# A change to a kernel

A Trainium2 kernel in raw Bass. Each change is traced through the code before it is run; then its result is given, and at the end why.

## The inputs

From the reference program:

~~~python
kernel_name = 'mk_sandwich_d1_jaxref_r8_8c529c'
~~~

The reference program's inputs, by name, type and shape:

~~~text
L0_attn_queries: float32 [8, 512, 128]
L0_attn_keys: float32 [1, 512, 128]
L0_attn_values: float32 [1, 512, 128]
L0_attn_Wq_w: float32 [128, 128]
L0_attn_Wq_b: float32 [128]
L0_attn_Wk_w: float32 [128, 128]
L0_attn_Wk_b: float32 [128]
L0_attn_Wv_w: float32 [128, 128]
L0_attn_Wv_b: float32 [128]
L0_ffn_in_proj_w: float32 [384, 128]
L0_ffn_in_proj_b: float32 [384]
L0_ffn_out_proj_w: float32 [128, 128]
L0_ffn_out_proj_b: float32 [128]
L0_ffn_ln1_g: float32 [128]
L0_ffn_ln1_b: float32 [128]
L0_ffn_ln2_g: float32 [128]
L0_ffn_ln2_b: float32 [128]
L0_ffn_wg: float32 [128, 8]
L0_ffn_w1: float32 [8, 128, 512]
L0_ffn_b1: float32 [8, 512]
L0_ffn_w2: float32 [8, 512, 128]
L0_ffn_b2: float32 [8, 128]
~~~

## The kernel

This version passes the check below. Parts that the changes do not touch are left out, as marked.

~~~python
import math
import numpy as np
P = 128
D = 128
B = 8
S = 512
G = S // P
NH, DH = 16, 8
NH2, HD2 = 4, 32
E, FF = 8, 512
E2 = E // 2
FC = FF // P
CAP = B * S // E
T = G * B
QB = 4
NQ = NH * B // QB
TC = S // P
PAIR = 2
BL = QB // PAIR
HALF = P // 2
PARTS = 3
PRODUCTS = [(0, 0), (1, 0), (2, 0), (0, 1), (1, 1), (0, 2)]
KROWS = DH * len(PRODUCTS)
SHIFT_ROW = KROWS
KALL = KROWS + PARTS
KPAD = 96
EPS = 1e-5
IT = NH // PAIR
NT = P // 16
QPG = 2
ACT_WEIGHS, POOL_SUMS = [0, 2, 4, 6], [0, 3, 5, 6]
DVE_WEIGHS = [b for b in range(B) if b not in ACT_WEIGHS]
DVE_SUMS = [b for b in range(B) if b not in POOL_SUMS]
def count(of, g, b):
    return len(of) * g + of.index(b) + 1
def four_back(g, b):
    return (g, b - 4) if b >= 4 else (g - 1, b + 4)
class Chain:
    def __init__(self, engine, sem):
        self.engine, self.sem, self.n = engine, sem, 0
    def done(self, ins):
        ins.then_inc(self.sem, 1)
        self.n += 1
        return ins
    def wait(self):
        self.engine.wait_ge(self.sem, self.n)
def build(nc, x, keys, values, wq, bq, wk, bk, wv, bv, win, bin_, wout, bout,
# ... lines 48 to 51 left out
    ALU, ACT, AX = mybir.AluOpType, mybir.ActivationFunctionType, mybir.AxisListType
    ADD, SUB, MUL, MAX = ALU.add, ALU.subtract, ALU.mult, ALU.max
    with ExitStack() as ctx:
        def sb(name, shape, dt=F32):
            return ctx.enter_context(nc.sbuf_tensor(name, shape, dt))
        def sem(name):
            return ctx.enter_context(nc.semaphore(name))
        q_dram = nc.dram_tensor("q_parts_dram", (PARTS, P, B * S), BF16, kind="Internal").ap()
        k_dram = nc.dram_tensor("k_rows_dram", (NH, KROWS, S), BF16, kind="Internal").ap()
        a_dram = nc.dram_tensor("attended_dram", (B, NH, DH + 1, S), F32, kind="Internal").ap()
        inv_dram = nc.dram_tensor("inverses_dram", (NH // G, S // D, B, D), F32, kind="Internal").ap()
        ps = ctx.enter_context(nc.psum_tensor("ps", [P, 8, 512], F32))
        X = sb("X", [P, G, B, D])
        XN = sb("XN", [P, G, B, D])
        w_in = sb("w_in", [P, 7, D])
        wT = sb("wT", [P, 7, D])
        bias_col = sb("bias_col", [P, 6])
# ... lines 69 to 74 left out
        W = sb("W", [P, E, D])
# ... lines 76 to 81 left out
        ident = sb("ident", [P, P])
# ... lines 83 to 91 left out
        def view(space, lo, dims, dt=F32, parts=P):
            n = int(np.prod(dims))
            words = n if dt == F32 else n // 2
            v = space[0:parts, lo:lo + words]
            if dt != F32:
                v = v.bitcast(dt)
            names = "abcd"[:len(dims)]
            if len(dims) == 1:
                return v
            return v.rearrange(f"p ({' '.join(names)}) -> p {' '.join(names)}", **dict(zip(names[1:], dims[1:])))
        featT = view(space1, 0, [B, S])
        INV = view(space1, 3072, [B, D])
        YT = view(space1, 0, [G, B, P])
        YT_tiles = view(space1, 0, [G, NT, B, 16])
        q_parts = view(space2, 0, [PARTS, B * S], BF16)
        QF, KF, VT = (view(space2, k * 2 * B * P, [2, NT, P]) for k in range(3))
        SE = view(space2, 0, [4, E, D])
        e_sum = view(space2, 4 * E * D, [len(DVE_SUMS), D])
        q_stack = view(space3, 0, [4, BL * S], BF16)
        EX = view(space3, 0, [QPG, 16, P])
# ... lines 112 to 115 left out
        ET = view(space4, 0, [QPG, 16, P])
        qf = [view(space5, 0, [S]), view(space5, S, [S]), view(space6, 0, [S]), view(space6, S, [S])]
        rest = view(space5, 1024, [2, S])
        v_heads = view(space5, 2048, [TC, NH, 32])
        OT = view(space5, 0, [G, B, P])
# ... lines 121 to 124 left out
        A = view(space6, 0, [G, B, D])
        k_rows = view(space7, 0, [2, S], BF16)
        SM = view(space8, 0, [16, P])
# ... lines 128 to 141 left out
        SC = sb("SC", [P, 2 * G, 16, B])
        PC = sb("PC", [P, 2 * G, 16, B])
# ... lines 144 to 159 left out
        s_xn, s_xt, s_xtc = sem("x_normed"), sem("x_turned"), sem("xT_copied")
        s_qp, s_qe, s_qs, s_qst = sem("q_projected"), sem("q_evacuated"), sem("q_split"), [sem("q_stored0"), sem("q_stored1")]
# ... lines 162 to 166 left out
        s_full, s_free = sem("rows_scored"), sem("rows_reduced")
# ... lines 168 to 174 left out
        (s_b1t, s_b1c, s_w1t, s_w1c, s_wu, s_Wc) = (sem(n) for n in
            ("b1_turned", "b1T_copied", "w1_turned", "w1T_copied", "w12_multiplied", "W_copied"))
# ... lines 177 to 190 left out
        UNITS = [[(g, b) for g in gs for b in bs] for bs in (range(0, QB), range(QB, B)) for gs in (range(0, 2), range(2, 4))]
# ... lines 192 to 210 left out
        def norm_invert(dve, ch, k, small):
            dve.wait_ge(s_sd, k + 1)
            ch.done(dve.reciprocal(small[:, 3, :], small[:, 2, :]))
            ch.wait()
        def norm_apply(dve, src, dst, small, which=range(B)):
            for b in which:
                ins = dve.tensor_scalar(dst(b), src(b), small[:, 0, b:b + 1], small[:, 3, b:b + 1], SUB, MUL)
            return ins
        def norm(dve, ch, k, src, dst):
            norm_variance(dve, ch, src, st6, small)
            norm_invert(dve, ch, k, small)
            return norm_apply(dve, src, dst, small)
        def tiles(t, g):
            return lambda b: t[:, g, b, :]
        LAST1, LAST2, NORM4 = G + 1, G + 2, 2 * G + 2
        LN1 = [G] + [G + 2 + g for g in range(1, G)]
        NORM = 8
        def root(act, k, small=small):
            act.wait_ge(s_var, k + 1)
            act.activation(small[:, 2, :], small[:, 2, :], ACT.Sqrt).then_inc(s_sd, 1)
        def project_q(act, b):
            act.wait_ge(s_qp, b + 1)
            if b >= QB:
                act.wait_ge(s_qs, b - QB + 1)
            act.activation(qf[b % QB], ps[:, b % QB, :], ACT.Relu, bias=bias_col[:, 0:1])
            act.activation(q_parts[:, 0, b * S:(b + 1) * S], ps[:, b % QB, :], ACT.Relu,
                           bias=bias_col[:, 0:1]).then_inc(s_qe, 1)
        W1T_BANK, W_BANK, C_BANK = 6, 5, 4
        def turn_b1(pe):
            for c in range(FC):
                mm = pe.transpose(ps[:, C_BANK, c * E:(c + 1) * E], b1_sb[:, c * P:(c + 1) * P], ident[0:E, 0:E])
            mm.then_inc(s_b1t, 1)
        def fold_weights(pe, r):
            pe.wait_ge(s_w12[r], 32)
            def turn_w1(e):
                if e >= 2:
                    pe.wait_ge(s_w1c, e - 1)
                for c in range(FC):
                    mm = pe.transpose(ps[:, W1T_BANK + e % 2, c * P:(c + 1) * P],
                                      w1_sb[r][:, e % E2, c * P:(c + 1) * P], ident[:])
                mm.then_inc(s_w1t, 1)
            turn_w1(E2 * r)
            pe.wait_ge(s_b1c, 1)
            for j in range(E2):
                e = E2 * r + j
                if j + 1 < E2:
                    turn_w1(e + 1)
                pe.wait_ge(s_w1c, e + 1)
                if j == 0 and r:
                    pe.wait_ge(s_Wc, r)
                for c in range(FC):
                    mm = pe.matmul(ps[:, W_BANK, j * D:(j + 1) * D], w1T[:, e % 2, c, :], w2_sb[r][j][:, c, :],
                                   start=(c == 0), stop=(c == FC - 1))
                mm.then_inc(s_wu, 1)
            for c in range(FC):
                for j in range(E2):
                    mm = pe.matmul(ps[32 * j:32 * j + 32, C_BANK, P * (1 + r):P * (2 + r)], b1T[:, c, E2 * r + j, :],
                                   w2_sb[r][j][:, c, :], start=(c == 0), stop=(c == FC - 1))
            mm.then_inc(s_bw, 1)
        def copy_weights(act, r):
            if r == 0:
                act.wait_ge(s_b1t, 1)
                act.wait_ge(s_const, 5)
                act.copy(b1T[:].rearrange("p c e z -> p (c e) z")[:, :, 0:1],
                         ps[:, C_BANK, 0:FC * E].rearrange("p (k o) -> p k o", o=1)).then_inc(s_b1c, 1)
            for e in range(E2 * r, E2 * r + E2):
                act.wait_ge(s_w1t, e + 1)
                if e >= 2:
                    act.wait_ge(s_wu, e - 1)
                act.copy(w1T[:, e % 2], ps[:, W1T_BANK + e % 2, :]).then_inc(s_w1c, 1)
                if e == 5:
                    root(act, 3)
        def copy_folded(act, r):
            act.wait_ge(s_wu, E2 * (r + 1))
            act.copy(W[:, E2 * r:E2 * r + E2].rearrange("p e d -> p (e d)"), ps[:, W_BANK, :]).then_inc(s_Wc, 1)
        def bcast(row, k):
            return row.rearrange("p (o f) -> p o f", o=1).broadcast_to([P, k, D])
        def back_end_sp(sp):
            for g in range(G):
                if g < G - 1:
                    sp.wait_ge(s_y2, g + 1)
                else:
                    sp.wait_ge(s_y2l, 1)
                sp.dma_start(out_tok[g], A[:, g]).then_inc(s_out, 16)
            sp.wait_ge(s_out, 16 * G)
# ... lines 296 to 317 left out
        def pool_divide(pool, ch, g):
            pool.wait_ge(s_al, 64 * (g + 1))
            pool.wait_ge(s_rb, 64 * (g + 1))
            ch.done(pool.tensor_tensor(A[:, g], A[:, g], INV, MUL))
            ch.wait()
            pool.tensor_tensor(A[:, g], A[:, g], XN[:, g], ADD).then_inc(s_r1, 1)
        def pool_residual(pool, ch, g):
            pool.wait_ge(s_st, 2 * g + 1)
            ch.done(pool_norm(pool, ch, A[:, g], A[:, g]))
            ch.wait()
            pool.tensor_tensor(X[:, g], X[:, g], A[:, g], ADD).then_inc(s_r2, 1)
        def pool_input(pool, ch, g):
            pool.wait_ge(s_st, 2 * g + 2)
            pool_norm(pool, ch, X[:, g], A[:, g]).then_inc(s_n2, 1)
            pool.wait_ge(s_n2, g + 1)
            pool.tensor_tensor(XN[:, g], A[:, g], bcast(rows[:, 4, :], B), ADD).then_inc(s_r3, 1)
        def dve_invert(dve, g):
            dve.wait_ge(s_dl, 64 * (g + 1))
            dve.reciprocal(den_sb[:], den_sb[:]).then_inc(s_rc, 1)
        def dve_statistics(dve, ready, g, src, tc):
            if tc == 0:
                dve.wait_ge(ready, g + 1)
            for b in (2 * tc, 2 * tc + 1):
                ins = dve.bn_stats(st6p[:, b, :], src[:, g, b, :])
            if tc == TC - 1:
                ins.then_inc(s_st, 1)
        def back_end_pool(pool, ch):
            def spread(g, half):
                q = QPG * g + half
                pool.wait_ge(s_soft, q + 1)
                if g:
                    pool.wait_ge(s_ext, 2 * q - 2)
                for h in range(NH2):
                    pool.tensor_tensor(
                        EX[:, half, 4 * h:4 * h + 4, :].rearrange("p t (m n) -> p t m n", n=16),
                        PC[:, q, 4 * h:4 * h + 4, :].rearrange("p t (m o) -> p t m o", o=1).broadcast_to([P, 4, B, 16]),
                        same_row[:].rearrange("p (o m n) -> p o m n", o=1, n=16).broadcast_to([P, 4, B, 16]),
                        MUL).then_inc(s_ex, 1)
# ... lines 356 to 365 left out
            pool.wait_ge(s_n2l, 1)
            pool.tensor_tensor(XN[:, G - 1], A[:, G - 1], bcast(rows[:, 4, :], B), ADD).then_inc(s_r3, 1)
            def add_up(g, b):
                if b in DVE_WEIGHS:
# ... lines 370 to 380 left out
            def affine(g):
                pool.wait_ge(s_n4, g + 1)
                ch.done(pool.tensor_tensor(A[:, g], A[:, g], bcast(rows[:, 2, :], B), MUL))
                ch.wait()
                pool.tensor_tensor(A[:, g], A[:, g], bcast(rows[:, 3, :], B), ADD).then_inc(s_aff, 1)
            def last_residual(g):
                pool.wait_ge(s_n5, g + 1)
                pool.tensor_tensor(same(A[:, g]), same(A[:, g]), same(X[:, g]), ADD).then_inc(s_y2, 1)
            def group(g, norm4, norm5):
                for b in POOL_SUMS:
                    add_up(g, b)
                    if b == 5 and norm4 and g < G - 1:
                        affine(g - 1)
                if norm5:
                    last_residual(g - 2)
# ... lines 396 to 400 left out
        EXPERT_BANKS = [4, 6, 2, 0]
        def back_end_pe(pe):
            def turn(src, banks, done):
                for b in range(B):
                    mm = pe.transpose(ps[:, banks + b // 4, (b % 4) * P:(b % 4 + 1) * P], src[:, b, :], ident[:])
                mm.then_inc(done, 1)
            def turn_tokens(g, bank=4):
                if g < G - 1:
                    pe.wait_ge(s_n2, g + 1)
                else:
                    pe.wait_ge(s_n2l, 1)
                turn(A[:, g], bank, s_t)
# ... lines 413 to 426 left out
            def scores2(q):
                g, half = q // QPG, q % QPG
                if q >= 1:
                    pe.wait_ge(s_msk, q)
                for t in range(4):
                    for h in range(NH2):
                        rows_h = slice(HD2 * h, HD2 * h + HD2)
                        mm = pe.matmul(ps[:, h, t * P:(t + 1) * P], QF[rows_h, g % 2, 4 * half + t, :],
                                       KF[rows_h, g % 2, 4 * half + t, :], start=True, stop=True)
                mm.then_inc(s_s2, 1)
            def route(g, bank):
                pe.wait_ge(s_y1c, 2 * g + 2)
                for b in range(B):
                    mm = pe.matmul(ps[:, bank, b * E:(b + 1) * E], YT[:, g, b, :], wg_sb[:], start=True, stop=True)
                mm.then_inc(s_lg, 1)
# ... lines 442 to 491 left out
            def experts(t):
                bank = EXPERT_BANKS[t % 4]
                for half in range(2):
                    pe.matmul(ps[:, bank + half, :], ones_stack[:], c_stack[:, half * 512:half * 512 + 512],
                              start=True, stop=False)
                    mm = pe.matmul(ps[:, bank + half, :], YT[:, t // B, t % B, :],
                                   W[:].rearrange("p e d -> p (e d)")[:, half * 512:half * 512 + 512],
                                   start=False, stop=True)
                mm.then_inc(s_xp, 1)
# ... lines 501 to 515 left out
            pe.matmul(ps[:, 0, 0:T * E], upper[:], mask1[:], start=True, stop=True)
            pe.matmul(ps[:, 1, 0:T * E], all_ones[:], mask1[:], start=True, stop=True).then_inc(s_cnt, 1)
            pe.wait_ge(s_gate, 1)
            for t in range(3, T):
# ... lines 520 to 526 left out
        def back_end_act(act):
            def copy_tokens(g, bank=4):
                act.wait_ge(s_t, g + 1)
                for half in range(2):
                    act.copy(YT_tiles[:, g, :, 4 * half:4 * half + 4, :].rearrange("p t b n -> p b t n"),
                             ps[:, bank + half, :].rearrange("p (b t n) -> p b t n", b=4, n=16)).then_inc(s_yt, 1)
            def project(g, between=None, bank=4):
                for j, dst, first in ((0, QF, bank + 2), (1, KF, bank)):
                    act.wait_ge(s_pj, 3 * g + j + 1)
                    act.activation(same(dst[:, g % 2]), ps[:, first:first + 2, :].rearrange("p a b -> p (a b)"),
                                   ACT.Identity, bias=bias_col[:, 3 + j:4 + j]).then_inc(s_qkv, 1)
                    if j == 0 and between:
                        between()
                act.wait_ge(s_pj, 3 * g + 3)
                act.copy(same(VT[:, g % 2]), ps[:, bank + 2:bank + 4, :].rearrange("p a b -> p (a b)")).then_inc(s_qkv, 1)
            copy_tokens(0)
            copy_tokens(1, 0)
            project(0)
            project(1, bank=0)
            def copy_y1(g, bank):
                act.wait_ge(s_y1t, g + 1)
                for half in range(2):
                    act.copy(same(YT[:, g, 4 * half:4 * half + 4]), ps[:, bank + half, :]).then_inc(s_y1c, 1)
            def copy_logits(g, bank):
                act.wait_ge(s_lg, g + 1)
                act.copy(logits[:, g * B * E:(g + 1) * B * E], ps[:, bank, 0:B * E]).then_inc(s_lgc, 1)
            def softmax_exp(q):
                act.wait_ge(s_sub, q + 1)
                act.activation(PC[:, q].rearrange("p a b -> p (a b)"), SC[:, q].rearrange("p a b -> p (a b)"),
                               ACT.Exp, scale=1.0 / math.sqrt(HD2)).then_inc(s_e2, 1)
# ... lines 557 to 586 left out
            for half in range(2):
                act.wait_ge(s_y1t, G + half)
                act.copy(same(YT[:, G - 1, QB * half:QB * half + QB]), ps[:, half, :]).then_inc(s_y1c, 1)
            copy_logits(G - 1, 0)
            act.wait_ge(s_oh, 1)
# ... lines 592 to 606 left out
            def apply(g, ready, scale, done, which=range(B)):
                act.wait_ge(ready, g + 1)
                for b in which:
                    ins = act.activation(A[:, g, b, :], A[:, g, b, :], ACT.Identity, scale=scale[:, 3, b:b + 1],
                                         bias=scale[:, 4, b:b + 1])
                ins.then_inc(done, 1)
            k4 = lambda g: NORM4 + 2 * g
            k5 = lambda g: NORM4 + 2 * g + 1
            def group(g, norm4, norm5):
                for b in ACT_WEIGHS:
                    weigh(g, b)
                    if b == ACT_WEIGHS[1] and norm5:
                        root(act, k5(g - 2), smallp)
                    if b == ACT_WEIGHS[1] and norm4:
                        root(act, k4(g - 1))
                    if b == ACT_WEIGHS[2] and norm4:
                        apply(g - 1, s_i4, small, s_n4)
                if norm5:
                    apply(g - 2, s_i5, smallp, s_n5)
# ... lines 626 to 635 left out
        def back_end_dve(dve, ch):
            def compact(q):
                dve.wait_ge(s_s2, q + 1)
                dve.tensor_tensor(SM[:], ps[:, 0:4, :].rearrange("p a (t f) -> p (a t) f", f=P),
                                  bcast(same_row[:], 16), MUL).then_inc(s_msk, 1)
                dve.wait_ge(s_msk, q + 1)
                ch.done(dve.tensor_reduce(SC[:, q], SM[:].rearrange("p a (m n) -> p a m n", n=16), AX.X, ADD))
                ch.wait()
                ch.done(dve.tensor_reduce(mx[:, q], SC[:, q], AX.X, MAX))
                ch.wait()
                dve.tensor_tensor(SC[:, q], SC[:, q], mx[:, q].rearrange("p (a o) -> p a o", o=1).broadcast_to([P, 16, B]),
                                  SUB).then_inc(s_sub, 1)
            def normalise(q):
                dve.wait_ge(s_e2, q + 1)
                ch.done(dve.tensor_reduce(sm2[:, q], PC[:, q], AX.X, ADD))
                ch.wait()
                ch.done(dve.reciprocal(sm2[:, q], sm2[:, q]))
                ch.wait()
                dve.tensor_tensor(PC[:, q], PC[:, q], sm2[:, q].rearrange("p (a o) -> p a o", o=1).broadcast_to([P, 16, B]),
                                  MUL).then_inc(s_soft, 1)
            def ln1(g, k):
                dve.wait_ge(s_op, g + 1)
                dve.tensor_tensor(same(A[:, g]), ps[:, 6:8, :].rearrange("p a b -> p (a b)"), same(XN[:, g]),
                                  ADD).then_inc(s_res, 1)
                dve.wait_ge(s_res, g + 1)
                return norm(dve, ch, k, tiles(A, g), tiles(A, g))
# ... lines 662 to 694 left out
            L = logits[:].rearrange("p (t e) -> p t e", e=E)
# ... lines 696 to 731 left out
            def tile(g, b):
                if b in DVE_WEIGHS:
                    dve.wait_ge(s_xp, B * g + b + 1)
                    g4, b4 = four_back(g, b)
                    if b4 in POOL_SUMS and not (g4 < 0):
                        dve.wait_ge(s_sp, count(POOL_SUMS, g4, b4))
                    bank = EXPERT_BANKS[b % 4]
                    dve.tensor_tensor(SE[:, b % 4], ps[:, bank:bank + 2, :].rearrange("p a (e d) -> p (a e) d", d=D),
                                      weight[:, (g * B + b) * E:(g * B + b) * E + E].rearrange("p (e o) -> p e o", o=1).broadcast_to([P, E, D]),
                                      MUL).then_inc(s_wd, 1)
            def sum_up(g, b):
                if b in DVE_WEIGHS:
                    dve.wait_ge(s_wd, count(DVE_WEIGHS, g, b))
                else:
                    dve.wait_ge(s_wa, count(ACT_WEIGHS, g, b))
                ch.done(dve.tensor_reduce(e_sum[:, DVE_SUMS.index(b)], SE[:, b % 4].rearrange("p e d -> p d e"), AX.X, ADD))
                ch.wait()
                dve.tensor_tensor(A[:, g, b, :], A[:, g, b, :], e_sum[:, DVE_SUMS.index(b)], ADD).then_inc(s_sv, 1)
            def shift(small):
                return dve.scalar_tensor_tensor(small[:, 4, :], small[:, 0, :], -1.0, small[:, 3, :], MUL, MUL)
            def variance4(g):
                dve.wait_ge(s_sp, len(POOL_SUMS) * (g + 1))
                dve.wait_ge(s_sv, len(DVE_SUMS) * (g + 1))
                if g >= 1:
                    dve.wait_ge(s_n4, g)
                norm_variance(dve, ch, tiles(A, g), st6, small)
            def scale4(g):
                norm_invert(dve, ch, NORM4 + 2 * g, small)
                shift(small).then_inc(s_i4, 1)
            def variance5(g, others_applied):
                dve.wait_ge(s_aff, g + 1)
                if others_applied:
                    dve.wait_ge(s_n5, g)
                norm_variance(dve, ch, tiles(A, g), st6p, smallp)
            def scale5(g):
                norm_invert(dve, ch, NORM4 + 2 * g + 1, smallp)
                shift(smallp).then_inc(s_i5, 1)
# ... lines 769 to 787 left out
            def affine(g):
                ch.done(dve.tensor_tensor(A[:, g], A[:, g], bcast(rows[:, 2, :], B), MUL))
                ch.wait()
                dve.tensor_tensor(A[:, g], A[:, g], bcast(rows[:, 3, :], B), ADD).then_inc(s_aff, 1)
# ... lines 792 to 810 left out
        def _(sp):
# ... lines 812 to 814 left out
            for j, row in enumerate((bq, bk, bv)):
                sp.dma_start(bias_col[:, j:j + 1], row.rearrange("(p o) -> p o", o=1)).then_inc(s_b, 16)
            sp.dma_start(bv_row[:], bv.rearrange("(o f) -> o f", o=1).broadcast_to([P, D])).then_inc(s_bc, 16)
            def load_weights(r):
                es = slice(E2 * r, E2 * r + E2)
                sp.dma_start(w1_sb[r], w1[es].rearrange("e p f -> p e f")).then_inc(s_w12[r], 16)
                if r == 0:
                    sp.dma_start(view(space4, E2 * FF, [E2, FC, D]),
                                 w2[es].rearrange("e (c p) d -> p e c d", p=P)).then_inc(s_w12[r], 16)
                else:
                    sp.dma_start(view(space3, 2048, [E2, FC, D]),
                                 w2[es].rearrange("e (c p) d -> p e c d", p=P)).then_inc(s_w12[r], 16)
            sp.dma_start(b1_sb[:], b1).then_inc(s_b1, 16)
            load_weights(0)
            for j in range(3):
                sp.dma_start(bias_col[:, 3 + j:4 + j], bin_[j * P:(j + 1) * P].rearrange("(p o) -> p o", o=1)).then_inc(s_bin, 16)
            load_weights(1)
            sp.wait_ge(s_ks, 1)
# ... lines 833 to 841 left out
            def store_q(half):
                sp.wait_ge(s_qs, QB * (half + 1))
                cols = slice(half * QB * S, (half + 1) * QB * S)
                sp.dma_start(q_dram[:, :, cols].rearrange("r p s -> p r s"), q_parts[:, :, cols]).then_inc(s_qst[half], 16)
            def load_stack(kappa):
                i, c = kappa // 4, kappa % 4
                buf = kappa % 4
                qs = slice(c * BL * S, (c + 1) * BL * S)
                for a in range(PAIR):
                    lo, r = (PAIR * i + a) * DH, HALF * a
                    for n in (3, 2, 1):
                        sp.dma_start(q_stack[r:r + n * DH, buf, :], q_dram[0:n, lo:lo + DH, qs]).then_inc(s_ql[buf], 16)
                        r += n * DH
            def load_keys(i):
                for a in range(PAIR):
                    sp.dma_start(k_rows[HALF * a:HALF * a + KROWS, i % 2, :], k_dram[PAIR * i + a]).then_inc(s_kl[i % 2], 16)
            def load_shift(kappa):
                for a in range(PAIR):
                    rows_a = slice(HALF * a + SHIFT_ROW, HALF * a + KALL)
                    turned = slice(PARTS * BL * TC * a, PARTS * BL * TC * (a + 1))
                    sp.dma_start(q_stack[rows_a, kappa % 4, :].rearrange("r (c s) -> r c s", s=P),
                                 max_turned[turned, kappa % 2, :]).then_inc(s_shift, 16)
            def store_attended(kappa):
                i, c = kappa // 4, kappa % 4
                for m in range(QB):
                    dst = a_dram[c * BL + m // PAIR, PAIR * i + m % PAIR]
                    sp.dma_start(dst, attended[32 * m:32 * m + DH + 1, kappa % 2, :]).then_inc(s_ast[kappa % 2], 16)
            def load_attended(g):
                for par in range(2):
                    sp.wait_ge(s_ast[par], 64 * 4 * (g + 1))
                for h in range(NH // G):
                    src = a_dram[:, g * (NH // G) + h:g * (NH // G) + h + 1, 0:DH, :]
                    sp.dma_start(A[32 * h:32 * h + 32, g:g + 1].rearrange("p o b f -> p (o b) f"),
                                 src.rearrange("b o d (j f) -> (o d j) b f", f=D)).then_inc(s_al, 16)
                    den = a_dram[:, g * (NH // G) + h:g * (NH // G) + h + 1, DH:DH + 1, :]
                    sp.dma_start(den_sb[32 * h:32 * h + 32], den.rearrange("b h o (j f) -> (h o j) b f", f=D)).then_inc(s_dl, 16)
            def store_inverses(g):
                sp.wait_ge(s_rc, g + 1)
                sp.dma_start(inv_dram.rearrange("h j b f -> (h j b) f"), den_sb[:]).then_inc(s_rs, 16)
            def load_inverses(g):
                sp.wait_ge(s_rs, 16 * (g + 1))
                for h in range(NH // G):
                    src = inv_dram[h:h + 1].rearrange("o j b f -> o j (b f)").broadcast_to([DH, S // D, B * D])
                    sp.dma_start(same(INV[32 * h:32 * h + 32]), src).then_inc(s_rb, 16)
            store_q(0)
            sp.wait_ge(s_kst, 16 * len(PRODUCTS))
            sp.wait_ge(s_const, 6)
            load_keys(0)
            sp.wait_ge(s_qst[0], 16)
            load_stack(0)
            load_stack(1)
            store_q(1)
            sp.wait_ge(s_qst[1], 16)
            load_stack(2)
            sp.wait_ge(s_csplit, 1)
            c_rows = c_stack[0:PARTS, :].rearrange("q (r j d) -> q r j d", r=2, d=D)
            for j in range(E2):
                sp.dma_start(c_rows[:, :, j, :], c_parts[32 * j:32 * j + 1]).then_inc(s_cl, 16)
            sp.wait_ge(s_free, 8 + 3)
            load_shift(0)
            def slot(kappa):
                if kappa + 3 < NQ:
                    if kappa:
                        sp.wait_ge(s_sc, 16 * kappa)
                    load_stack(kappa + 3)
                    if (kappa + 3) % 4 == 0:
                        load_keys((kappa + 3) // 4)
                if kappa:
                    sp.wait_ge(s_pve, kappa)
                    store_attended(kappa - 1)
                if kappa + 1 < NQ:
                    sp.wait_ge(s_free, 17 + 9 * kappa + (3 if kappa + 2 < NQ else 1))
                    load_shift(kappa + 1)
            for kappa in range(NQ):
                g, c = kappa // 8, kappa % 8
# ... lines 917 to 930 left out
        def _(pool):
# ... lines 932 to 943 left out
            ch.wait()
            pool.tensor_copy(ident16[:], ident[:]).then_inc(s_const, 1)
            pool.memset(v_heads[:], 0.0).then_inc(s_vset, 1)
            pool.wait_ge(s_vset, 1)
            pool.memset(v_heads[:, :, :, DH:DH + 1], 1.0).then_inc(s_vset, 1)
            pool.memset(b1T[:], 0.0)
            pool.memset(b2_sb[:], 0.0)
            pool.memset(k_rows, -1.0).then_inc(s_const, 1)
            pool.memset(c_stack[:], 0.0).then_inc(s_const, 1)
            def split_max(count, par):
                pool.wait_ge(s_free, count)
                m, r = (t[:, par].rearrange("p (a c) -> p a c", a=PAIR) for t in (row_max, max_rest))
                parts = [max_parts[:, par, :, k, :] for k in range(PARTS)]
                ch.done(pool.tensor_copy(parts[0], m))
                ch.wait()
                ch.done(pool.tensor_tensor(r, m, parts[0], SUB))
                ch.wait()
                ch.done(pool.tensor_copy(parts[1], r))
                ch.wait()
                pool.tensor_tensor(parts[2], r, parts[1], SUB).then_inc(s_split, 1)
# ... lines 964 to 994 left out
        def ring(n):
            return ps[:, 2 * (n % 2):2 * (n % 2) + 2, :]
        col_bank = lambda u: 4 + u % 3
        PV = 7
        @block.tensor
        def _(pe):
            pe.wait_ge(s_const, 4)
            pe.wait_ge(s_w, 16 * 5)
            for j in range(7):
                mm = pe.transpose(ps[:, 4 + j // 4, (j % 4) * P:(j % 4 + 1) * P], w_in[:, j, :], ident[:])
            mm.then_inc(s_wt, 1)
            pe.wait_ge(s_kv, 32)
            for a in range(2):
                for c in range(TC):
                    mm = pe.transpose(ps[:, 6 + a, c * P:(c + 1) * P], kv_in[:, a, c, :], ident[:])
            mm.then_inc(s_kvt, 1)
            pe.wait_ge(s_wtc, 1)
            pe.wait_ge(s_kvtc, 1)
            pe.matmul(ps[:, 4, :], wT[:, 1, :], kvT[:, 0, :], start=True, stop=True).then_inc(s_kp, 1)
            for c in range(TC):
                mm = pe.matmul(ps[:, 5, c * P:(c + 1) * P], kvT[:, 1, c * P:(c + 1) * P], wT[:, 2, :],
                               start=True, stop=True)
            mm.then_inc(s_vp, 1)
            def turn_unit(u):
                pe.wait_ge(s_xn, u + 1)
                for g, b in UNITS[u]:
                    mm = pe.transpose(ps[:, b % QB, g * P:(g + 1) * P], XN[:, g, b, :], ident[:])
                mm.then_inc(s_xt, 1)
            def project_half(half):
                for b in range(QB * half, QB * half + QB):
                    pe.wait_ge(s_xtc, b + 1)
                    pe.matmul(ps[:, b % QB, :], wT[:, 0, :], featT[:, b, :], start=True, stop=True).then_inc(s_qp, 1)
            turn_unit(0)
            turn_unit(1)
            project_half(0)
            pe.wait_ge(s_kpe, 1)
            pe.wait_ge(s_vpe, 1)
            pe.wait_ge(s_b1, 16)
            turn_b1(pe)
            fold_weights(pe, 0)
            pe.wait_ge(s_qe, QB)
            turn_unit(2)
            fold_weights(pe, 1)
            turn_unit(3)
            project_half(1)
            def score_rows(n, kappa, item, waits):
                if waits is not None:
                    pe.wait_ge(s_free, waits)
                for a in range(PAIR):
                    rows_a = slice(HALF * a, HALF * a + KROWS)
                    mm = pe.matmul(ring(n)[:, a, :], q_stack[rows_a, kappa % 4, item * P:item * P + P],
                                   k_rows[rows_a, kappa // 4 % 2, :], start=True, stop=True)
                mm.then_inc(s_full, 1)
            def turn_max(n, par, waits, split):
                pe.wait_ge(s_free, waits)
                pe.wait_ge(s_split, split)
                dst = ps[0:PARTS * QB * TC, 2 * (n % 2), 0:P // 2].bitcast(BF16)
                pe.transpose(dst, max_parts[:, par].rearrange("p a r c -> p (a r c)"), ident16[:]).then_inc(s_full, 1)
            def score_columns(u, kappa, tc, m, waits):
                if waits is not None:
                    pe.wait_ge(s_pr, waits)
                rows_a = slice(HALF * (m % PAIR), HALF * (m % PAIR) + KALL)
                b = m // PAIR
                pe.matmul(ps[:, col_bank(u), :], k_rows[rows_a, kappa // 4 % 2, tc * P:(tc + 1) * P],
                          q_stack[rows_a, kappa % 4, b * S:(b + 1) * S], start=True, stop=True).then_inc(s_sc, 1)
            def multiply_v(kappa, tc):
                for m in range(QB):
                    mm = pe.matmul(ps[32 * m:32 * m + 32, PV, :], v_heads[:, tc, PAIR * (kappa // 4) + m % PAIR, :],
                                   probs[:, tc % 2, m, :], start=(tc == 0), stop=(tc == TC - 1))
                if tc == TC - 1:
                    mm.then_inc(s_pv, 1)
            pe.wait_ge(s_kl[0], 32)
            pe.wait_ge(s_ql[0], 96)
            pe.wait_ge(s_qe, B)
            n = 0
            for item in range(8):
                score_rows(n, 0, item, n - 1 if n >= 2 else None)
                n += 1
            pe.wait_ge(s_ql[1], 96)
            for item in range(8):
                score_rows(n, 1, item, n - 1)
                n += 1
                if item == 1:
                    turn_max(n, 0, n - 1, 1)
                    n += 1
            assert n == 17
            pe.wait_ge(s_shift, 32)
            pe.wait_ge(s_Wc, 2)
            pe.wait_ge(s_csum, 1)
            pe.wait_ge(s_vb, TC)
            for m in range(QB):
                score_columns(m, 0, 0, m, None if m < 3 else 1)
            def slot(kappa):
                n = 17 + 9 * kappa
                ahead, following = kappa + 2 < NQ, kappa + 1 < NQ
                for tc in range(TC):
                    final = not following and tc == TC - 1
                    for pair in range(2):
                        if ahead:
                            if tc == 0 and pair == 0:
                                pe.wait_ge(s_ql[(kappa + 2) % 4], 96 * ((kappa + 2) // 4 + 1))
                                if (kappa + 2) % 4 == 0:
                                    i = (kappa + 2) // 4
                                    pe.wait_ge(s_kl[i % 2], 32 * (i // 2 + 1))
                            score_rows(n, kappa + 2, 2 * tc + pair, n - 1)
                            n += 1
                        if final:
                            continue
                        if tc == TC - 1 and pair == 0:
                            pe.wait_ge(s_shift, 32 * (kappa + 2))
                        for m in (2 * pair, 2 * pair + 1):
                            u = 16 * kappa + 4 * (tc + 1) + m
                            score_columns(u, kappa + 1 if tc == TC - 1 else kappa, (tc + 1) % TC, m, u - 2)
                    if tc == 0 and following:
                        turn_max(n, (kappa + 1) % 2, n - 1, kappa + 2)
                        n += 1
                    if tc == 0 and kappa:
                        pe.wait_ge(s_pve, kappa)
                    pe.wait_ge(s_pr, 16 * kappa + 4 * tc + 4)
                    multiply_v(kappa, tc)
# ... lines 1115 to 1118 left out
        def _(act):
# ... lines 1120 to 1125 left out
            act.dma_start(w_in[:, 6, :], wout).then_inc(s_w, 16)
            root(act, 0)
            act.wait_ge(s_wt, 1)
            act.copy(wT[:].rearrange("p j f -> p (j f)"),
                     ps[:, 4:6, :].rearrange("p a b -> p (a b)")[:, 0:7 * P]).then_inc(s_wtc, 1)
            act.wait_ge(s_kvt, 1)
            act.copy(kvT, ps[:, 6:8, :]).then_inc(s_kvtc, 1)
            root(act, 1)
            act.wait_ge(s_b, 16 * 3)
            act.wait_ge(s_kp, 1)
            act.activation(k_rest[:, 0], ps[:, 4, :], ACT.Relu, bias=bias_col[:, 1:2]).then_inc(s_kpe, 1)
            def project_half(half):
                act.wait_ge(s_xt, 2 * (half + 1))
                for b in range(QB * half, QB * half + QB):
                    act.copy(featT[:, b], ps[:, b % QB, :]).then_inc(s_xtc, 1)
                    if b % QB in (1, 2):
                        project_q(act, b - 1)
                if half == 0:
                    root(act, 2)
                for b in range(QB * half + QB - 2, QB * half + QB):
                    project_q(act, b)
            project_half(0)
            copy_weights(act, 0)
            copy_folded(act, 0)
            copy_weights(act, 1)
            copy_folded(act, 1)
            project_half(1)
            act.wait_ge(s_bin, 16 * 3)
            def exps(kappa, tc):
                for m in range(QB):
                    u = 16 * kappa + 4 * tc + m
                    act.wait_ge(s_sc, u + 1)
                    act.activation(probs[:, tc % 2, m, :], ps[:, col_bank(u), :], ACT.Exp,
                                   scale=1.0 / math.sqrt(DH)).then_inc(s_pr, 1)
            exps(0, 0)
            for kappa in range(NQ):
                for tc in range(1, TC):
                    exps(kappa, tc)
                if kappa + 1 < NQ:
                    exps(kappa + 1, 0)
                act.wait_ge(s_pv, kappa + 1)
                if kappa >= 2:
                    act.wait_ge(s_ast[kappa % 2], 64 * (kappa // 2))
                act.copy(attended[:, kappa % 2, :], ps[:, PV, :]).then_inc(s_pve, 1)
            back_end_act(act)
        @block.vector
        def _(dve):
            ch = Chain(dve, s_dc)
            def norm_unit(u):
                dve.wait_ge(s_x[u], 32)
                at = lambda t: lambda j: t[:, UNITS[u][j][0], UNITS[u][j][1], :]
                norm(dve, ch, u, at(X), at(XN)).then_inc(s_xn, 1)
            norm_unit(0)
            norm_unit(1)
            dve.wait_ge(s_kpe, 1)
            ch.done(dve.tensor_copy(k_parts[:, 0], k_rest[:, 0]))
            ch.wait()
            ch.done(dve.tensor_tensor(k_rest[:, 1], k_rest[:, 0], k_parts[:, 0], SUB))
            ch.wait()
            ch.done(dve.tensor_copy(k_parts[:, 1], k_rest[:, 1]))
            ch.wait()
            dve.tensor_tensor(k_parts[:, 2], k_rest[:, 1], k_parts[:, 1], SUB).then_inc(s_ks, 1)
            dve.wait_ge(s_vp, 1)
            dve.wait_ge(s_bc, 16)
            dve.tensor_tensor(v_tmp[:], ps[:, 5, :].rearrange("p (c f) -> p c f", c=TC),
                              bv_row[:].rearrange("p (o f) -> p o f", o=1).broadcast_to([P, TC, D]), ADD).then_inc(s_vpe, 1)
            dve.wait_ge(s_vpe, 1)
            dve.wait_ge(s_vset, 2)
            for c in range(TC):
                dve.tensor_scalar(v_heads[:, c, :, 0:DH], v_tmp[:, c, :].rearrange("p (h d) -> p h d", d=DH),
                                  0.0, None, MAX).then_inc(s_vb, 1)
            def split_q(b):
                cols = slice(b * S, (b + 1) * S)
                dve.wait_ge(s_qe, b + 1)
                ch.done(dve.tensor_tensor(rest[:, b % 2], qf[b % QB], q_parts[:, 0, cols], SUB))
                ch.wait()
                ch.done(dve.tensor_copy(q_parts[:, 1, cols], rest[:, b % 2]))
                ch.wait()
                dve.tensor_tensor(q_parts[:, 2, cols], rest[:, b % 2], q_parts[:, 1, cols], SUB).then_inc(s_qs, 1)
            norm_unit(2)
            for b in range(QB):
                split_q(b)
            norm_unit(3)
            for b in range(QB, B):
                split_q(b)
            def reduce_rows(n, par, item):
                dve.wait_ge(s_full, n + 1)
                dve.tensor_reduce(row_max[:, par].rearrange("p (a c) -> p a c", a=PAIR)[:, :, item], ring(n), AX.X,
                                  MAX).then_inc(s_free, 1)
            def copy_turned(n, par):
                dve.wait_ge(s_full, n + 1)
                src = ps[0:PARTS * QB * TC, 2 * (n % 2), 0:P // 2].bitcast(BF16)
                dve.tensor_copy(max_turned[:, par, :], src).then_inc(s_free, 1)
            n = 0
            for item in range(8):
                reduce_rows(n, 0, item)
                n += 1
            dve.wait_ge(s_bw, 2)
            dve.wait_ge(s_b2, 16 * E2)
            dve.tensor_tensor(c_row[:], ps[:, C_BANK, P:3 * P].rearrange("p (r d) -> p r d", d=D), b2_sb[:],
                              ADD).then_inc(s_csum, 1)
            for item in range(8):
                reduce_rows(n, 1, item)
                n += 1
                if item == 1:
                    copy_turned(n, 0)
                    n += 1
            def slot(kappa, between):
                n = 17 + 9 * kappa
                for tc in range(TC):
                    if kappa + 2 < NQ:
                        if tc == 0:
                            dve.wait_ge(s_split, kappa + 1)
                        for pair in range(2):
                            reduce_rows(n, kappa % 2, 2 * tc + pair)
                            n += 1
                    if tc == 0 and kappa + 1 < NQ:
                        if kappa:
                            dve.wait_ge(s_shift, 32 * kappa)
                        copy_turned(n, (kappa + 1) % 2)
                        n += 1
                    between(tc)
            for kappa in range(NQ):
                g, c = kappa // 8, kappa % 8
                def between(tc):
                    if g and c == 1 and tc == 2:
                        dve_invert(dve, g - 1)
                    if g and c == 4:
                        dve_statistics(dve, s_r1, g - 1, A, tc)
                    if g and c == 6:
                        dve_statistics(dve, s_r2, g - 1, X, tc)
# ... lines 1257 to 1259 left out
NAMES = ["L0_attn_queries", "L0_attn_keys", "L0_attn_values", "L0_attn_Wq_w", "L0_attn_Wq_b", "L0_attn_Wk_w",
# ... lines 1261 to 1263 left out
def kernel(**inputs):
# ... lines 1265 to 1269 left out
    for name in NAMES:
        a = np.ascontiguousarray(inputs[name])
        arrays[f"in_{name}"] = a
        args.append(nc.dram_tensor(f"in_{name}", a.shape, mybir.dt.from_np(a.dtype), kind="ExternalInput").ap())
    args.append(nc.dram_tensor("out_0", (B, S, D), mybir.dt.float32, kind="ExternalOutput").ap())
# ... lines 1275 to 1278 left out
~~~

## The check

Each version is built for the chip and then run in the instruction-level simulator with its race detector on. The run must end, and the outputs must be finite and agree with the reference within bounds. A version can fail by a data race, a semaphore race, a deadlock, NaN or inf, wrong values, a read of memory that it has not written, or a refusal by the build. The simulator fills memory that was never written with NaN and refuses most reads of bytes that still belong to an earlier tile.

## Change 1, to the kernel above

~~~diff
--- before.py
+++ after.py
@@ -228,12 +228,13 @@
         def root(act, k, small=small):
             act.wait_ge(s_var, k + 1)
             act.activation(small[:, 2, :], small[:, 2, :], ACT.Sqrt).then_inc(s_sd, 1)
+        q_bank = lambda b: b if b < QB else 6 + b % 2
         def project_q(act, b):
             act.wait_ge(s_qp, b + 1)
             if b >= QB:
                 act.wait_ge(s_qs, b - QB + 1)
-            act.activation(qf[b % QB], ps[:, b % QB, :], ACT.Relu, bias=bias_col[:, 0:1])
-            act.activation(q_parts[:, 0, b * S:(b + 1) * S], ps[:, b % QB, :], ACT.Relu,
+            act.activation(qf[b % QB], ps[:, q_bank(b), :], ACT.Relu, bias=bias_col[:, 0:1])
+            act.activation(q_parts[:, 0, b * S:(b + 1) * S], ps[:, q_bank(b), :], ACT.Relu,
                            bias=bias_col[:, 0:1]).then_inc(s_qe, 1)
         W1T_BANK, W_BANK, C_BANK = 6, 5, 4
         def turn_b1(pe):
@@ -278,7 +279,7 @@
                 if e >= 2:
                     act.wait_ge(s_wu, e - 1)
                 act.copy(w1T[:, e % 2], ps[:, W1T_BANK + e % 2, :]).then_inc(s_w1c, 1)
-                if e == 5:
+                if e == 2:
                     root(act, 3)
         def copy_folded(act, r):
             act.wait_ge(s_wu, E2 * (r + 1))
@@ -890,6 +891,8 @@
             sp.wait_ge(s_qst[0], 16)
             load_stack(0)
             load_stack(1)
+            sp.wait_ge(s_free, 9)
+            load_shift(0)
             store_q(1)
             sp.wait_ge(s_qst[1], 16)
             load_stack(2)
@@ -897,8 +900,6 @@
             c_rows = c_stack[0:PARTS, :].rearrange("q (r j d) -> q r j d", r=2, d=D)
             for j in range(E2):
                 sp.dma_start(c_rows[:, :, j, :], c_parts[32 * j:32 * j + 1]).then_inc(s_cl, 16)
-            sp.wait_ge(s_free, 8 + 3)
-            load_shift(0)
             def slot(kappa):
                 if kappa + 3 < NQ:
                     if kappa:
@@ -1018,25 +1019,27 @@
             def turn_unit(u):
                 pe.wait_ge(s_xn, u + 1)
                 for g, b in UNITS[u]:
-                    mm = pe.transpose(ps[:, b % QB, g * P:(g + 1) * P], XN[:, g, b, :], ident[:])
+                    mm = pe.transpose(ps[:, b, g * P:(g + 1) * P], XN[:, g, b, :], ident[:])
                 mm.then_inc(s_xt, 1)
-            def project_half(half):
-                for b in range(QB * half, QB * half + QB):
-                    pe.wait_ge(s_xtc, b + 1)
-                    pe.matmul(ps[:, b % QB, :], wT[:, 0, :], featT[:, b, :], start=True, stop=True).then_inc(s_qp, 1)
+            def turn_batch(b):
+                pe.wait_ge(s_xn, 4)
+                if b >= QB + 2:
+                    pe.wait_ge(s_qe, b - 1)
+                for g in range(G):
+                    mm = pe.transpose(ps[:, q_bank(b), g * P:(g + 1) * P], XN[:, g, b, :], ident[:])
+                mm.then_inc(s_xt, 1)
+            def project_batch(b):
+                pe.wait_ge(s_xtc, b + 1)
+                pe.matmul(ps[:, q_bank(b), :], wT[:, 0, :], featT[:, b, :], start=True, stop=True).then_inc(s_qp, 1)
             turn_unit(0)
             turn_unit(1)
-            project_half(0)
+            for b in range(QB):
+                project_batch(b)
             pe.wait_ge(s_kpe, 1)
             pe.wait_ge(s_vpe, 1)
             pe.wait_ge(s_b1, 16)
             turn_b1(pe)
             fold_weights(pe, 0)
-            pe.wait_ge(s_qe, QB)
-            turn_unit(2)
-            fold_weights(pe, 1)
-            turn_unit(3)
-            project_half(1)
             def score_rows(n, kappa, item, waits):
                 if waits is not None:
                     pe.wait_ge(s_free, waits)
@@ -1063,20 +1066,27 @@
                                    probs[:, tc % 2, m, :], start=(tc == 0), stop=(tc == TC - 1))
                 if tc == TC - 1:
                     mm.then_inc(s_pv, 1)
+            pe.wait_ge(s_Wc, 1)
+            turn_batch(QB)
             pe.wait_ge(s_kl[0], 32)
             pe.wait_ge(s_ql[0], 96)
+            pe.wait_ge(s_qe, QB)
+            score_rows(0, 0, 0, None)
+            score_rows(1, 0, 1, None)
+            for b in range(QB, B):
+                project_batch(b)
+                if b + 1 < B:
+                    turn_batch(b + 1)
+                    for item in (2 * (b - QB) + 2, 2 * (b - QB) + 3):
+                        score_rows(item, 0, item, item - 1)
+            turn_max(8, 0, 7, 1)
             pe.wait_ge(s_qe, B)
-            n = 0
-            for item in range(8):
-                score_rows(n, 0, item, n - 1 if n >= 2 else None)
-                n += 1
+            fold_weights(pe, 1)
             pe.wait_ge(s_ql[1], 96)
+            n = 9
             for item in range(8):
                 score_rows(n, 1, item, n - 1)
                 n += 1
-                if item == 1:
-                    turn_max(n, 0, n - 1, 1)
-                    n += 1
             assert n == 17
             pe.wait_ge(s_shift, 32)
             pe.wait_ge(s_Wc, 2)
@@ -1134,22 +1144,24 @@
             act.wait_ge(s_b, 16 * 3)
             act.wait_ge(s_kp, 1)
             act.activation(k_rest[:, 0], ps[:, 4, :], ACT.Relu, bias=bias_col[:, 1:2]).then_inc(s_kpe, 1)
-            def project_half(half):
-                act.wait_ge(s_xt, 2 * (half + 1))
-                for b in range(QB * half, QB * half + QB):
-                    act.copy(featT[:, b], ps[:, b % QB, :]).then_inc(s_xtc, 1)
-                    if b % QB in (1, 2):
-                        project_q(act, b - 1)
-                if half == 0:
-                    root(act, 2)
-                for b in range(QB * half + QB - 2, QB * half + QB):
-                    project_q(act, b)
-            project_half(0)
+            def copy_batch(b):
+                act.wait_ge(s_xt, 2 if b < QB else b - 1)
+                act.copy(featT[:, b], ps[:, q_bank(b), :]).then_inc(s_xtc, 1)
+            for b in range(QB):
+                copy_batch(b)
+                if b:
+                    project_q(act, b - 1)
+            project_q(act, QB - 1)
+            root(act, 2)
             copy_weights(act, 0)
             copy_folded(act, 0)
+            copy_batch(QB)
+            for b in range(QB, B):
+                if b + 1 < B:
+                    copy_batch(b + 1)
+                project_q(act, b)
             copy_weights(act, 1)
             copy_folded(act, 1)
-            project_half(1)
             act.wait_ge(s_bin, 16 * 3)
             def exps(kappa, tc):
                 for m in range(QB):
@@ -1189,25 +1201,23 @@
             dve.wait_ge(s_bc, 16)
             dve.tensor_tensor(v_tmp[:], ps[:, 5, :].rearrange("p (c f) -> p c f", c=TC),
                               bv_row[:].rearrange("p (o f) -> p o f", o=1).broadcast_to([P, TC, D]), ADD).then_inc(s_vpe, 1)
+            def split_q(b):
+                cols = slice(b * S, (b + 1) * S)
+                dve.wait_ge(s_qe, b + 1)
+                ch.done(dve.tensor_tensor(rest[:, b % 2], qf[b % QB], q_parts[:, 0, cols], SUB))
+                ch.wait()
+                ch.done(dve.tensor_copy(q_parts[:, 1, cols], rest[:, b % 2]))
+                ch.wait()
+                dve.tensor_tensor(q_parts[:, 2, cols], rest[:, b % 2], q_parts[:, 1, cols], SUB).then_inc(s_qs, 1)
+            for b in range(QB):
+                split_q(b)
+            norm_unit(2)
+            norm_unit(3)
             dve.wait_ge(s_vpe, 1)
             dve.wait_ge(s_vset, 2)
             for c in range(TC):
                 dve.tensor_scalar(v_heads[:, c, :, 0:DH], v_tmp[:, c, :].rearrange("p (h d) -> p h d", d=DH),
                                   0.0, None, MAX).then_inc(s_vb, 1)
-            def split_q(b):
-                cols = slice(b * S, (b + 1) * S)
-                dve.wait_ge(s_qe, b + 1)
-                ch.done(dve.tensor_tensor(rest[:, b % 2], qf[b % QB], q_parts[:, 0, cols], SUB))
-                ch.wait()
-                ch.done(dve.tensor_copy(q_parts[:, 1, cols], rest[:, b % 2]))
-                ch.wait()
-                dve.tensor_tensor(q_parts[:, 2, cols], rest[:, b % 2], q_parts[:, 1, cols], SUB).then_inc(s_qs, 1)
-            norm_unit(2)
-            for b in range(QB):
-                split_q(b)
-            norm_unit(3)
-            for b in range(QB, B):
-                split_q(b)
             def reduce_rows(n, par, item):
                 dve.wait_ge(s_full, n + 1)
                 dve.tensor_reduce(row_max[:, par].rearrange("p (a c) -> p a c", a=PAIR)[:, :, item], ring(n), AX.X,
@@ -1216,20 +1226,18 @@
                 dve.wait_ge(s_full, n + 1)
                 src = ps[0:PARTS * QB * TC, 2 * (n % 2), 0:P // 2].bitcast(BF16)
                 dve.tensor_copy(max_turned[:, par, :], src).then_inc(s_free, 1)
-            n = 0
             for item in range(8):
-                reduce_rows(n, 0, item)
-                n += 1
+                reduce_rows(item, 0, item)
+            split_q(QB)
+            copy_turned(8, 0)
+            for b in range(QB + 1, B):
+                split_q(b)
             dve.wait_ge(s_bw, 2)
             dve.wait_ge(s_b2, 16 * E2)
             dve.tensor_tensor(c_row[:], ps[:, C_BANK, P:3 * P].rearrange("p (r d) -> p r d", d=D), b2_sb[:],
                               ADD).then_inc(s_csum, 1)
             for item in range(8):
-                reduce_rows(n, 1, item)
-                n += 1
-                if item == 1:
-                    copy_turned(n, 0)
-                    n += 1
+                reduce_rows(9 + item, 1, item)
             def slot(kappa, between):
                 n = 17 + 9 * kappa
                 for tc in range(TC):
~~~

### Trace

1. Hunks in order.
 - `q_bank`: batches 0-3 use banks 0-3, 4 and 6 use bank 6, 5 and 7 use bank 7; `project_q` reads there.
 - `root(act, 3)` moves from e == 5 to e == 2 (`s_var`, `s_sd`, `small`).
 - SP: `load_shift(0)` moves ahead of `store_q(1)`, and its wait drops from `s_free` 11 to 9.
 - PE: `turn_unit` is kept for units 0 and 1; new `turn_batch` and `project_batch`; the `s_qe` QB wait, `turn_unit(2)`, `fold_weights(1)`, `turn_unit(3)` and `project_half(1)` leave their place.
 - PE: the first rows interleave with batches 4-7; `turn_max` becomes n = 8; `fold_weights(1)` follows; rows of kappa 1 are n = 9..16.
 - ACT: `copy_batch` loops; the second half moves between the two weight rounds.
 - DVE: `split_q` 0-3, norms 2 and 3, `v_heads`, rows 0-7, `split_q(4)`, `copy_turned(8)`, `split_q` 5-7, c_row, rows 9-16.

2. First half. `UNITS[0]` and `UNITS[1]` cover batches 0-3 and all four g, so `s_xt` is 2 and `copy_batch(0..3)` waits for exactly that. `project_batch(b)` waits `s_xtc` b+1, so bank b is copied before it is overwritten. ACT reaches `project_q(b-1)` after copying b, and `s_qp` b needs only `s_xtc` b, already incremented. No cycle here.

3. Second-half counts. `turn_batch(4)` makes `s_xt` 3 and `copy_batch(4)` waits b-1 = 3; batch 5 waits 4, batch 6 waits 5, batch 7 waits 6. Each matches. `turn_batch` waits `s_xn` 4, so XN of units 2 and 3 is written.

4. Is bank 6 or 7 still read when batches 4 and 5 enter? `fold_weights(0)` used 6 and 7 for w1 transposes, and its e = 3 step waits `s_w1c` 4, after ACT read both. The earlier kvT contents were covered by `s_kvtc`. `s_Wc` 1 comes later still. Bank 6 is reused by batch 6 after `pe.wait_ge(s_qe, b - 1)` = 5, which is batch 4's second activation; the Trainium skill's ScalarE queue is strict FIFO, so the first activation has gone before. Batch 7 waits 6. `fold_weights(1)` returns to 6 and 7 after `pe.wait_ge(s_qe, B)`. Closed.

5. Banks 4 and 5. The `s_kpe` and `s_vpe` waits remain before `turn_b1` and `fold_weights(0)`. In round 1 the j = 0 step waits `s_Wc` 1 before bank 5. Bank 4 holds C_BANK sums at columns P to 3P until c_row, which waits `s_bw` 2; `score_columns` waits `s_csum` and `s_Wc` 2. Nothing new writes bank 4 in between.

6. Ring banks 0-3. Rows 0 and 1 carry no `s_free` wait; do batches 0-3 still sit there? `pe.wait_ge(s_qe, QB)` now stands directly before them, and by then ACT has finished reading. Trips: b = 4 gives items 2, 3 waiting `s_free` 1, 2; b = 5 gives 4, 5 waiting 3, 4; b = 6 gives 6, 7 waiting 5, 6; b = 7 gives none. Eight rows, each after the reader of two before. `turn_max(8, 0, 7, 1)` writes bank 0, whose last row n = 6 is freed at 7. Row 9 waits 8 (n = 7 freed), row 10 waits 9 (`copy_turned`). The last is n = 16, so n == 17 holds.

7. DVE agrees: `reduce_rows(item)` waits `s_full` 1..8, `copy_turned(8, 0)` waits 9, rows 9+item wait 10..17. `s_free` is 8 after kappa 0, 9 after the copy and 17 after kappa 1. The kappa 0 and final totals are unchanged, so a Pool split waiting on 8 or 17 still means those row sets. The printed caller counts of `split_max` are absent.

8. Shift load. With `s_free` 9 `max_turned[:, 0]` is written. Its rows are 48-50 and 112-114 of buffer 0; `score_rows` reads only KROWS = 48 rows per half, so no overlap. Buffer 0's stack load covers rows 48a-free ranges 0-47 and 64-111. The next write of `max_turned[:, 0]` waits `s_shift` 32. PE's wait of 32 still precedes the first `score_columns`.

9. Could the engines cycle? ACT's `root(2)` needs `s_var` 3: DVE reaches it after `split_q(3)`, whose `s_qe` 4 ACT has already given. `root(3)` at e = 2 needs norm 3's variance, which follows norm 2, released by `root(2)`. Then `s_xn` 4 arrives without PE help. Had it stayed at e = 5, `turn_batch(4)` would have starved; the move closes that.

10. PE's row start needs `s_ql[0]` 96: SP's `store_q(0)` needs `s_qs` 4, met early. `project_batch(5)` needs copy 5, done before `project_q(4)`. `turn_batch(6)` needs `s_qe` 5, and `project_q(4)` needs `s_qp` 5 and `s_qs` 1. `turn_batch(7)` needs `project_q(5)`, served likewise. `project_q(7)` needs `s_qs` 4, already there, so DVE being busy with rows does not block ACT.

11. `turn_max` needs `s_split` 1, and only afterwards does PE run `fold_weights(1)`, which gives `s_bw` 2 and then `s_csum`. Does Pool split c before its first `split_max`? That would lock. The Pool caller lines are left out, so this is not guessed; in the printed code `split_max` waits only for `s_free`. SP's `s_free` 9 follows from `split_max`, PE and `split_q(4)` (`s_qe` 5), none of which wait for `store_q(1)`.

12. SP `store_q(1)` needs `s_qs` 8: `split_q` 5-7 follow `copy_turned(8)`, before c_row. `s_ql[1]` was loaded earlier. Good.

13. Longer lives: `v_tmp` now survives `split_q`, and `w1_sb[1]`, `b1T` survive rows 0-7 and batches 4-7. Their placement lines are left out. `w2_sb[1]` is loaded at space3 word 2048; `q_stack` is 4 × 1024 bf16 = 2048 words, ending there. `rest` occupies space5 1024-2047 and `v_heads` starts at 2048. `v_heads` is needed only after `s_vb` TC. No printed overlap.

14. `qf` and `rest` reuse: batch 4 rewrites `qf[0]` after `s_qs` 1; `rest` alternates on one engine behind chain waits. `small` between norms 2 and 3 is reused on DVE behind chain waits, with `s_sd` 3 then 4.

15. Weighing: every printed wait matches its increments. The riskiest new access is batch 6's transpose into bank 6 under ACT's read of batch 4, closed by `pe.wait_ge(s_qe, b - 1)`. What remains open is hidden Pool order and hidden buffer placement. The forecast is a pass.

Verdict before the run: it passes the check (chance of passing: 78 in 100).

### Result

The version passed the check. It also gave the right result on a Trainium2 chip.

## Why change 1 passed

A near version deadlocked:

~~~text
DeadlockException: Deadlock detected!
simulate(): machine quiescent with 61 timeline(s) still parked — deadlock:
  core 0 I-1438: parked on SemWait { wait: SyncWait { sync_type: semaphore, id: 167, ant_name: Some("b1T_copied"), wait_mode: sem_ge_imm, wait_value: Some(1), wait_reg: None }, receive_overhead_ns: 29 }
  core 0 I-5048: parked on SemWait { wait: SyncWait { sync_type: semaphore, id: 135, ant_name: Some("variance_ready"), wait_mode: sem_ge_imm, wait_value: Some(3), wait_reg: None }, receive_overhead_ns: 8 }
~~~

From that version to this one:

~~~diff
--- before.py
+++ after.py
@@ -280,5 +280,5 @@
                     act.wait_ge(s_wu, e - 1)
                 act.copy(w1T[:, e % 2], ps[:, W1T_BANK + e % 2, :]).then_inc(s_w1c, 1)
-                if e == 3:
+                if e == 2:
                     root(act, 3)
         def copy_folded(act, r):
@@ -1150,9 +1150,8 @@
             for b in range(QB):
                 copy_batch(b)
-                if b in (1, 2):
+                if b:
                     project_q(act, b - 1)
+            project_q(act, QB - 1)
             root(act, 2)
-            for b in range(QB - 2, QB):
-                project_q(act, b)
             copy_weights(act, 0)
             copy_folded(act, 0)
~~~

The change puts `split_q(0)` to `split_q(3)` ahead of `norm_unit(2)` on DVE, so `variance_ready` reaches 3 only after all four splits. `split_q(3)` waits `dve.wait_ge(s_qe, b + 1)`, that is 4, and only `project_q` on ACT increments `s_qe`. ACT must therefore issue `project_q(act, 3)` before `root(act, 2)`, which waits `s_var` for 3. The passing text does: `if b:` issues 0, 1 and 2 in the loop, then `project_q(act, QB - 1)`, then `root(act, 2)`.

The near version issued only 0 and 1 (`if b in (1, 2):`) before `root(act, 2)`. `s_qe` stopped at 2, `split_q(2)` waited for 3, and `norm_unit(2)` was never reached. The message shows this: `variance_ready` with value 3 is `root(act, 2)`. The `b1T_copied` wait is likely PE in `fold_weights`, starved because `copy_weights(act, 0)` stands behind that root. The DVE wait is not among the printed lines.

The other edit, `e == 3` to `e == 2`, is not the cause: both lie in round 0, and `root(act, 3)` would wait for 4. In the starting kernel the old root order was safe because `norm_unit(2)` preceded every `split_q`.

The rule, a cycle of waits between in-order streams, comes from code and message.

The trace in hindsight. The forecast was right. Step 9 decided it: `root(2)` needs `s_var` 3, reached after `split_q(3)`, "whose `s_qe` 4 ACT has already given". That is exactly the order the near version broke. Its remark about e == 5 also holds: `copy_batch(QB)` precedes round 1 and needs `s_xn` 4 through `turn_batch(QB)`. But its "Then `s_xn` 4 arrives without PE help" is false: before `root(act, 3)` at e == 2, ACT waits `s_b1t` 1, `s_w1t` 3 and `s_wu` 1, all from PE. There is no cycle because PE gives them in `turn_b1` and `fold_weights(pe, 0)`, ahead of `turn_batch(QB)`.

Step 6 overcounts: "Eight rows, each after the reader of two before". Six rows (items 2 to 7) wait on `s_free`; rows 0 and 1 pass `None` and rest on `pe.wait_ge(s_qe, QB)`, as that step says earlier.

Steps 11 and 13 left Pool's order and buffer placement open, on left-out lines; the pass settles both for this version.

To carry over. When work on one engine is moved ahead of a step that another engine waits for, list the increments the moved work needs from the waiting engine, directly or through other engines, and check that it issues all of them before that wait.
